# A change to a kernel

A Trainium2 kernel in raw Bass. Each change is traced through the code before it is run; then its result is given, and at the end why.

## The inputs

The reference program's inputs, by name, type and shape:

~~~text
x: float32 [8, 512, 256]
cond_8: float32 [8, 8]
L0_cond_skill_gate: float32 [8, 256, 1024]
L0_cond_skill_up: float32 [8, 256, 1024]
L0_cond_skill_down: float32 [8, 1024, 256]
L0_cond_shared_gate: float32 [256, 1024]
L0_cond_shared_up: float32 [256, 1024]
L0_cond_shared_down: float32 [1024, 256]
L1_cond_W_base: float32 [256, 256]
L1_cond_b_base: float32 [256]
L1_cond_As: float32 [8, 16, 256]
L1_cond_Bs: float32 [8, 256, 16]
~~~

## The kernel

This version passes the check below. Parts that the changes do not touch are left out, as marked.

~~~python
from contextlib import ExitStack
import concourse.bass as bass
from concourse import mybir
ALU = mybir.AluOpType
ACT = mybir.ActivationFunctionType
AX_X = mybir.AxisListType.X
F32 = mybir.dt.float32
F32R = mybir.dt.float32r
U32 = mybir.dt.uint32
P = 128
TOP_K = 2
MOE_SCALE = 1.0 / 12
LORA_SCALE = 32.0 / 16
GATE, UP = 0, 1
# ... lines 15 to 19 left out
PRODUCTS = [(0, A11, B11, True), (2, S1, T1, True), (3, S3, T3, True), (1, S2, T2, True),
            (0, A12, B21, False), (2, S4, B22, False), (3, A22, T4, False)]
NP = len(PRODUCTS)
BANKS = [0, 2, 3, 1]
def cond_resid_kernel(nc, x, cond, skill_gate, skill_up, skill_down, shared_gate, shared_up,
                      shared_down, w_base, b_base, lora_a, lora_b, out):
    B, S, H = x.shape
    E, _, I = skill_gate.shape
    R = lora_a.shape[1]
    HC = H // P
    IC = I // P
    PAIRS = IC // 2
    PW = 2 * P
    TT = S // P
    K = TOP_K * IC
    Q = B // 2
# ... lines 36 to 53 stand in the diff
        def sb(name, shape, dt=F32):
            return ctx.enter_context(nc.sbuf_tensor(name, shape, dt))
        def psum(name):
            return ctx.enter_context(nc.psum_tensor(name, [P, 512], F32))
        def sem(name):
            return ctx.enter_context(nc.semaphore(name))
        wide = sb("wide", [P, PAIRS, 2 * 2 * NP * P], F32R)
        sh_dn = sb("sh_dn", [P, 2 * PAIRS * 2 * H], F32R)
        xc = [sb(f"xc{n}", [P, 2 * NP * S], F32R) for n in range(2)]
        inner_s = [sb(f"inner_{n}", [P, 4, S], F32R) for n in ("hi", "lo")]
        raw01 = sb("raw01", [P, 2, 6 * PW])
        xbuf = sb("xbuf", [P, 12 * PW])
        post = sb("post", [P, 11 * S])
# ... lines 67 to 69 left out
        w_eff = sb("w_eff", [P, HC * H])
# ... lines 71 to 94 left out
        xt_dram = nc.dram_tensor("xt_scratch", [B, P, HC * S], F32, kind="Internal").ap()
        sh_dram = nc.dram_tensor("sh_scratch", [B, P, HC * S], F32, kind="Internal").ap()
        rights_dram = nc.dram_tensor("rights_scratch", [B - 1, P, 2 * NP * HS], F32, kind="Internal").ap()
        LO = 2 * NP * P
        def left(j, hl, part, n):
            at = hl * LO + (part * NP + n) * P
# ... lines 101 to 104 left out
        def left_c(hl, part, c):
            at = hl * LO + (part * NP + S1 + 2 * c) * P
            return wide[:, 0, at:at + 2 * P]
        def shared_down_of(hl, j, p, m):
            at = ((hl * PAIRS + j) * 2 + p) * H + m * P
            return sh_dn[:, at:at + P]
        def shared_down_pair(hl, j):
            at = (hl * PAIRS + j) * 2 * H
            return sh_dn[:, at:at + 2 * H]
        def right(q, hl, n):
            at = (hl * NP + n) * S
            return xc[q % 2][:, at:at + S]
        def xt(r, c):
            at = (r * HC + c) * S
# ... lines 119 to 128 left out
        s_tmp = stage[:, 1, :].rearrange("p (g n c) -> p g n c", g=2, n=4)
# ... lines 130 to 132 left out
        raw = [raw01[:, 0, :], raw01[:, 1, :], xbuf[:, 0:6 * PW], xbuf[:, 6 * PW:12 * PW]]
        def raw_gu(slot):
            return raw[slot][:, 0:4 * PW]
        def raw_dn(slot):
            return raw[slot][:, 4 * PW:6 * PW]
        def raw4(j):
            return raw[j % 2][:, 0:4 * PW].rearrange("p (g n c) -> p g n c", g=2, n=4)
# ... lines 140 to 156 stand in the diff
                return xc[0][:, 4096 + hl * 1024:4096 + (hl + 1) * 1024]
# ... lines 158 to 169 stand in the diff
            if n in (T1, T2, T3, T4):
                return sums_x(par, hl)[:, (n - T1) * HS:(n - T1 + 1) * HS]
            at = {B11: 0, B21: S, B22: S + HS}[n]
            return x_cur(par, hl)[:, at:at + HS]
        def x_cur(par, hl):
            return xc[0][:, par * 2048 + hl * 1024:par * 2048 + (hl + 1) * 1024]
        sums_1 = [x_cur(1, n) for n in range(2)]
        a_s = [xc[1][:, n * H:(n + 1) * H] for n in range(2)]
        bw_s = [xc[1][:, 512 + n * H:512 + (n + 1) * H] for n in range(2)]
        w_eff_s = [xc[1][:, 1024 + n * 512:1024 + (n + 1) * 512] for n in range(2)]
# ... lines 180 to 183 left out
        xf = post[:, 9 * S:11 * S]
# ... lines 185 to 200 left out
        raw_landed = [sem(f"raw_landed{j}") for j in range(PAIRS)]
# ... lines 202 to 208 left out
        xf_landed = sem("xf_landed")
        base_landed = sem("base_landed")
# ... lines 211 to 214 left out
        product_done = sem("product_done")
# ... lines 216 to 219 left out
        down_done = sem("down_done")
# ... lines 221 to 235 left out
        weights_hi = sem("weights_hi")
# ... lines 237 to 240 left out
        w_eff_hi = sem("w_eff_hi")
# ... lines 242 to 248 left out
        sh_inner_ready = sem("sh_inner_ready")
# ... lines 250 to 256 left out
        weights_ready = sem("weights_ready")
        x_ready = sem("x_ready")
# ... lines 259 to 265 left out
        w_eff_done = sem("w_eff_done")
        w_eff_ready = sem("w_eff_ready")
        o_ready = sem("o_ready")
        o_t_done = sem("o_t_done")
        ex_product = sem("ex_product")
        ex_copied = sem("ex_copied")
        ex_v_done = sem("ex_v_done")
        ex_u1_done = sem("ex_u1_done")
        ex_c_done = sem("ex_c_done")
        ex_c22_done = sem("ex_c22_done")
        ex_gelu = sem("ex_gelu")
        ex_mul = sem("ex_mul")
# ... lines 278 to 283 stand in the diff
        ex_t_ready = sem("ex_t_ready")
        ident_zero = sem("ident_zero")
# ... lines 286 to 291 left out
        base_ready = sem("base_ready")
# ... lines 293 to 305 left out
        def products(u, part, n):
            return 8 * PAIRS + NP * matrix_no(u, part) + n + 1
        def rights(q, n):
            return 4 if q == 0 else 4 + NP * (q - 1) + n
# ... lines 310 to 328 stand in the diff
            sg = shared_gate.rearrange("(c p) i -> p c i", p=P)
            su = shared_up.rearrange("(c p) i -> p c i", p=P)
            sd = shared_down.rearrange("(j c p) h -> j p c h", p=P, c=2)
            def load_gate_up(j):
                cols = slice(j * PW, (j + 1) * PW)
                sp.dma_start(raw_part(j % 2, GATE), sg[:, :, cols]).then_inc(sh_landed[j], 16)
                sp.dma_start(raw_part(j % 2, UP), su[:, :, cols]).then_inc(sh_landed[j], 16)
            def load_down(j):
                sp.dma_start(raw_dn(j % 2).rearrange("p (c h) -> p c h", c=2), sd[j]).then_inc(dn_landed[j], 16)
            def load_routed(b, s, pairs):
                e = sp.value_load(top_e[0:1, b, s:s + 1], min_val=0, max_val=E - 1)
                gate = sk_gate[bass.ds(e, 1)].rearrange("e p c i -> (e p) c i")
                up = sk_up[bass.ds(e, 1)].rearrange("e p c i -> (e p) c i")
                down = sk_down[bass.ds(e, 1)].rearrange("e j p c h -> (e j) p c h")
                for j in pairs:
                    if s > 0:
                        sp.wait_ge(weights_ready, b * (TOP_K * PAIRS) + j + 1)
                    else:
                        sp.wait_ge(weights_ready, b * (TOP_K * PAIRS) - PAIRS + j + 1)
# ... lines 348 to 356 stand in the diff
                    for g in range(4):
# ... lines 358 to 360 left out
            def store_xt(qn, r):
# ... lines 362 to 365 left out
                sp.dma_start(xt_dram[2 * qn + r], xbuf[:, r * 2 * S:(r + 1) * 2 * S]).then_inc(xt_stored[r], 16)
# ... lines 367 to 463 left out
            sp.dma_start(xf_first, xt_dram[1]).then_inc(x0_landed, 16)
            sp.wait_ge(ex_t_made, 2)
            fill_slot(3, gate0, up0, down0)
            sp.wait_ge(ex_t_ready, 2)
# ... lines 468 to 470 left out
            load_routed(0, 1, range(0, 2))
            def store_blocks(b):
                rows = out[b].rearrange("(a r t) h -> r t a h", r=32, t=TT)
                for m in range(HC):
                    sp.wait_ge(o_ready, b * 2 + m + 1)
                    for g in range(4):
                        h0 = m * P + 32 * g
                        sp.dma_start(rows[:, :, :, h0:h0 + 32],
                                     o_blk[32 * g:32 * (g + 1), m, :].rearrange("r (t a h) -> r t a h", t=TT, h=32))\
# ... lines 480 to 486 stand in the diff
                    sp.wait_ge(sh_stored, 16 * (B - 2))
# ... lines 488 to 490 left out
                    sp.dma_start(xf, xt_dram[b]).then_inc(xf_landed, 16)
# ... lines 492 to 501 left out
                    sp.wait_ge(sums_stored, 16)
# ... lines 503 to 523 stand in the diff
                row(i * 2 + 1, 1, False, False)
# ... lines 525 to 531 left out
        def _(pool):
# ... lines 533 to 571 left out
            for u in range(NU):
# ... lines 573 to 592 left out
                if q > 0:
                    c22(u, UP)
# ... lines 595 to 599 left out
                if u < PAIRS - 1:
                    pool.wait_ge(sh_landed[u + 1], 32)
# ... lines 602 to 613 stand in the diff
                G.tensor_tensor(s1, a21, a22, ALU.add).then_inc(ex_s1_made, 1)
                G.tensor_tensor(s3, a11, a21, ALU.subtract)
                pool.wait_ge(ex_s1_made, 2 * st + 1)
                G.tensor_tensor(s2, s1, a11, ALU.subtract).then_inc(ex_s1_made, 1)
                pool.wait_ge(ex_s1_made, 2 * st + 2)
                G.tensor_tensor(s4, a12, s2, ALU.subtract).then_inc(ex_s_made, 1)
            def ex_c22(b, n_s):
                st = seven_no(b, n_s)
                pool.wait_ge(ex_v_done, st + 1)
                pool.wait_ge(ex_u1_done, st + 1)
                for part in (GATE, UP):
                    half = slice(part * HS, (part + 1) * HS)
                    last = G.tensor_tensor(ex_v[:, half], ex_v[:, half], ex_u1[:, half], ALU.add)
                last.then_inc(ex_c22_done, 1)
            def row_sum(b):
                pool.wait_ge(base_landed, b * 16 + 16)
                for n in range(4):
                    part = slice(n * HS, (n + 1) * HS)
                    done = G.tensor_tensor(base[:, part], base[:, part], xf[:, part], ALU.add)
# ... lines 633 to 654 stand in the diff
            row(B - 1, False, True)
        @block.tensor
        def _(pe):
# ... lines 658 to 663 left out
            def output(j, part, t, bank):
# ... lines 665 to 667 left out
                last.then_inc(product_done, 1)
# ... lines 669 to 770 left out
            for u in range(1, NU):
# ... lines 772 to 776 left out
                else:
                    matrix(u, GATE)
                    shared_down_part(u - 1, 0)
                    matrix(u, UP)
                    shared_down_part(u - 1, 1)
            def project(par, k, dst, part):
                j, p = k % IC // 2, k % 2
                for c in range(HC):
                    last = product(dst[:], [ex_gu(hl, j, part, c, p) for hl in range(2)],
                                   [x_cur(par, hl)[:, c * S:(c + 1) * S] for hl in range(2)],
                                   c == 0, c == HC - 1)
                return last
# ... lines 789 to 799 stand in the diff
                    elif n == 3:
                        pe.wait_ge(gelu_done, whole(b, k, first))
                    elif n in (4, 5):
                        pe.wait_ge(ex_copied, 2 * st + n - 3)
                    else:
# ... lines 805 to 811 stand in the diff
            def down_chunk(k, first):
                return 1 - k % 2 if k // 2 in sevens_of(first) else k % 2
            def down(b, k, first):
                j, p = k % IC // 2, down_chunk(k, first)
                pe.wait_ge(inner_ready, b * K + k + 1)
                for m in range(HC):
                    last = product(ps_acc[m][:], [ex_dn(hl, j, p, m) for hl in range(2)],
                                   [v[:, k % 4, :] for v in inner_s], k == 0, k == K - 1)
                    if k == K - 1 and m < HC - 1:
                        last.then_inc(sum_done, 1)
                last.then_inc(down_done, 1)
# ... lines 823 to 884 left out
            def row(b, par, first, steps=range(K)):
                for k in steps:
# ... lines 887 to 901 left out
                    st = seventh(b, k, first)
# ... lines 903 to 951 left out
        def _(act):
            def take_hi(dst, src):
                return nc.scalar.copy(dst, src)
# ... lines 955 to 959 left out
            def split_sums(j):
                act.wait_ge(s_made, j + 1)
                act.wait_ge(product_done, 8 * (j + 1))
                take_hi(lefts(j, 0, slice(0, 2), S2, S1 + 1), s_tmp).then_inc(left_hi, 1)
# ... lines 964 to 970 left out
            def split_right(qn, n, src):
                if qn > 0 and n == B11:
                    if qn > 1:
                        act.wait_ge(product_done, products(PAIRS * (qn - 1) - 1, UP, NP - 1)
# ... lines 975 to 977 left out
                if qn > 0 and n in (B11, B21, B22):
                    act.wait_ge(xt_in, 4 * (qn - 1) + (3 if n == B11 else 4))
                    take_hi(both(right(qn, 0, n)), src).then_inc(right_hi, 1)
                else:
                    take_hi(right(qn, 0, n), src).then_inc(right_hi, 1)
# ... lines 983 to 995 stand in the diff
            act.wait_ge(ident_ready, 1)
            gelu_of(table[:], ident[:, 0:1])
            def inner_part(u, t):
# ... lines 999 to 1001 left out
                take_hi(inner_s[0][:, t, :], i_t[t]).then_inc(sh_inner_hi, 1)
            def gelu_block(u, t, bank):
                act.wait_ge(product_done, blocks(u, GATE, t))
# ... lines 1005 to 1007 left out
            def copy_out(u, part):
                m = matrix_no(u, part)
                for n, to, bank in ((0, u1, 0), (1, v57, 2)):
                    act.wait_ge(product_done, products(u, part, n))
# ... lines 1012 to 1126 left out
                        .then_inc(o_t_done, 1)
            def layer1_hi(b):
# ... lines 1129 to 1145 stand in the diff
                    if n == 0:
                        act.wait_ge(ex_mul, 3 * st)
                    nc.scalar.copy(to, ring[bank][:]).then_inc(ex_copied, 1)
            def ex_gelu_of(b, k, n_s, first):
                st = seven_no(b, n_s)
                act.wait_ge(ex_product, st * NP + 5)
                act.wait_ge(mul_done, whole(b, k, first))
                gelu_of(gelu[0][:, 0:HS], ring[0][:, 0:HS]).then_inc(ex_gelu, 1)
                act.wait_ge(ex_c_done, 2 * st + 1)
                gelu_of(gelu[0][:, HS:S], ex_c12[:, 0:HS]).then_inc(ex_gelu, 1)
                act.wait_ge(ex_c_done, 2 * st + 2)
                act.wait_ge(ex_c22_done, st + 1)
                gelu_of(gelu[1].rearrange("p (t n) -> p t n", t=2), ex_c2[:, :, 0:HS]).then_inc(ex_gelu, 1)
            def ex_inner_hi(b, k, n_s):
                st = seven_no(b, n_s)
                for i in range(2):
                    act.wait_ge(ex_mul, 3 * st + 2 + i)
                    act.wait_ge(down_done, b * K + k + i - 3)
                    take_hi(inner_s[0][:, k % 4 + i, :], inner[i]).then_inc(inner_hi, 1)
            def row(b, par, first, last):
# ... lines 1166 to 1187 stand in the diff
                    act.wait_ge(gate_done, whole(b, k, first) + 1)
                    if k < 2 and first:
                        act.wait_ge(sh_mul, 4 * (NU - 1) + k + 1)
                    elif k // 2 - 1 in sevens_of(first) or k < 2:
                        act.wait_ge(ex_mul, 3 * seventh(b, k, first))
                    else:
# ... lines 1194 to 1205 stand in the diff
                        if not first:
                            act.wait_ge(fold_done, b)
                        nc.scalar.activation(bw_s[0], b_t[:], ACT.Identity, scale=coef_now[:, par, TOP_K:TOP_K + 1])\
                            .then_inc(bw_hi, 1)
                    act.wait_ge(mul_done, whole(b, k, first) + 1)
                    if k >= 4 or not first:
                        act.wait_ge(down_done, b * K + k - 3)
                    else:
                        act.wait_ge(sh_down_done, 2 * NU - 1 + k // 2)
                    take_hi(inner_s[0][:, k % 4, :], inner[k % 2]).then_inc(inner_hi, 1)
# ... lines 1216 to 1223 stand in the diff
                    if first and k == CONST_STEP:
                        act.wait_ge(layer1_landed, 6 * 16)
# ... lines 1226 to 1238 stand in the diff
                row(i * 2 + 1, 1, False, False)
                row(i * 2 + 2, 0, False, False)
            row(B - 1, 1, False, True)
            for n, (c, cols) in enumerate(LAST_PARTS):
                act.wait_ge(x1_done, (B - 1) * 2 + n + 1)
                take_hi(x1_s[0][:, c, cols], x1[:, c * S:(c + 1) * S][:, cols]).then_inc(x1_hi, 1)
        @block.vector
        def _(dve):
            V = nc.vector
            def take_lo(dst, src, hi):
                return V.tensor_tensor(dst, src, hi.bitcast(F32), ALU.subtract)
# ... lines 1250 to 1253 left out
            def split_sums(j):
                dve.wait_ge(left_hi, LEFT_SUMS[j])
                take_lo(lefts(j, 1, slice(0, 2), S2, S1 + 1), s_tmp, lefts(j, 0, slice(0, 2), S2, S1 + 1))\
                    .then_inc(left_ready, 1)
            def split_shared_down(j):
                dve.wait_ge(sh_dn_hi, j + 1)
                take_lo(shared_down_pair(1, j), raw_dn(j % 2), shared_down_pair(0, j)).then_inc(sh_dn_ready, 1)
            def split_right(qn, n, src, done):
                dve.wait_ge(right_hi, done)
                if qn > 0 and n in (B11, B21, B22):
                    take_lo(both(right(qn, 1, n)), src, both(right(qn, 0, n))).then_inc(right_ready, 1)
                else:
                    take_lo(right(qn, 1, n), src, right(qn, 0, n)).then_inc(right_ready, 1)
            def turn_x(qn, r):
                dve.wait_ge(x_landed[r], 16 + 128 * qn)
                if qn > 1:
                    dve.wait_ge(right_hi, rights(qn - 1, NP))
                    dve.wait_ge(right_ready, rights(qn - 1, NP))
                dve.wait_ge(xt_stored[r], 16 * qn)
                blk = x_blk1 if qn == 1 and r == 1 else x_blk
                for c in range(HC):
                    V.transpose(xt(r, c), blk[:, c, :]).then_inc(xt_in, 1)
# ... lines 1276 to 1286 stand in the diff
                if u > 0:
                    dve.wait_ge(sh_inner_hi, 4 * (u - 1) + t + 1)
                V.tensor_tensor(i_t[t], g_t[t], ring[bank][:], ALU.mult).then_inc(sh_mul, 1)
            def sums(u, part):
                m = matrix_no(u, part)
                dve.wait_ge(product_done, products(u, part, 2))
                dve.wait_ge(copied, 2 * m + 2)
                V.tensor_tensor(v57, ring[3][:], v57, ALU.add).then_inc(v_done, 1)
                dve.wait_ge(product_done, products(u, part, 3))
                V.tensor_tensor(u1, ring[1][:], u1, ALU.add).then_inc(u1_done, 1)
            def off_diagonals(u, part):
                m = matrix_no(u, part)
                dve.wait_ge(u1_done, m + 1)
                for n in range(2):
                    to = (g_t if part == GATE else i_t)[1 + n]
                    dve.wait_ge(product_done, products(u, part, 5 + n))
# ... lines 1303 to 1463 left out
            def layer1_sum(b):
                dve.wait_ge(base_ready, b + 1)
                for m in range(HC):
                    if m < HC - 1:
                        dve.wait_ge(sum_done, b + 1)
                    else:
                        dve.wait_ge(down_done, b * K + K)
                    V.tensor_tensor(x1[:, m * S:(m + 1) * S], ps_acc[m][:], base[:, m * S:(m + 1) * S],
                                    ALU.add).then_inc(x1_done, 1)
            def layer1_lo(b):
                dve.wait_ge(x1_hi, b * 2 + 2)
                take_lo(x1_s[1], x1.rearrange("p (c s) -> p c s", c=HC), x1_s[0]).then_inc(x1_ready, 1)
            def turn_output(b):
# ... lines 1477 to 1485 stand in the diff
            def ex_seven(b, par, k, n_s):
                st = seven_no(b, n_s)
                s = k // IC
                dve.wait_ge(ex_product, st * NP + 3)
                dve.wait_ge(ex_copied, 2 * st + 2)
                V.tensor_tensor(ex_v, ring[3][:], ex_v, ALU.add).then_inc(ex_v_done, 1)
                dve.wait_ge(ex_product, st * NP + 4)
                V.tensor_tensor(ex_u1, ring[1][:], ex_u1, ALU.add).then_inc(ex_u1_done, 1)
                dve.wait_ge(ex_gelu, 3 * st + 1)
                dve.wait_ge(inner_ready, b * K + k)
                ex_inner(par, s, inner[0][:, 0:HS], gelu[0][:, 0:HS], ring[0][:, HS:S])
                dve.wait_ge(ex_product, st * NP + 6)
                dve.wait_ge(ex_u1_done, st + 1)
                V.tensor_tensor(ex_c12, ring[2][:], ex_u1, ALU.add).then_inc(ex_c_done, 1)
                dve.wait_ge(ex_product, st * NP + 7)
                V.tensor_tensor(ex_c21, ring[3][:], ex_u1, ALU.add).then_inc(ex_c_done, 1)
                dve.wait_ge(ex_gelu, 3 * st + 2)
                dve.wait_ge(ex_c_done, 2 * st + 1)
                ex_inner(par, s, inner[0][:, HS:S], gelu[0][:, HS:S], ex_c12[:, HS:S])
                dve.wait_ge(ex_gelu, 3 * st + 3)
                dve.wait_ge(ex_c_done, 2 * st + 2)
                dve.wait_ge(ex_mul, 3 * st + 2)
                ex_inner(par, s, inner[1].rearrange("p (t n) -> p t n", t=2),
                         gelu[1].rearrange("p (t n) -> p t n", t=2), ex_c2[:, :, HS:S])
                for i in range(2):
                    dve.wait_ge(inner_hi, b * K + k + i + 1)
                    take_lo(inner_s[1][:, k % 4 + i, :], inner[i], inner_s[0][:, k % 4 + i, :])                        .then_inc(inner_ready, 1)
            def row(b, par, first, last):
                split_at = SPLIT_FIRST if first else SPLIT_LATER
                sums_at = SUMS_FIRST if first else SUMS_LATER
                def split_pair(pr):
                    if pr < 2 * PAIRS:
# ... lines 1518 to 1527 stand in the diff
                    take_lo(x_cur(1 - par, 1)[:, cols], xf[:, cols], x_cur(1 - par, 0)[:, cols]).then_inc(x_ready, 1)
                for k in range(K):
                    s = k // IC
# ... lines 1531 to 1542 stand in the diff
                    if k % 2 == 0 and (k // 2 - 1 in sevens_of(first) or (k == 0 and not first)):
                        dve.wait_ge(inner_ready, b * K + k)
# ... lines 1545 to 1551 left out
                    V.scalar_tensor_tensor(out=inner[k % 2], in0=gelu[k % 2], scalar=coef_now[:, par, s:s + 1],
                                           in1=ring[2 + k % 2][:], op0=ALU.mult, op1=ALU.mult)\
                        .then_inc(mul_done, 1)
                    if k == L1_STEP + 1 and not first:
                        turn_output(b - 1)
# ... lines 1557 to 1563 stand in the diff
                        dve.wait_ge(bw_hi, b + 1)
                        V.scalar_tensor_tensor(out=bw_s[1], in0=b_t[:], scalar=coef_now[:, par, TOP_K:TOP_K + 1],
                                               in1=bw_s[0].bitcast(F32), op0=ALU.mult, op1=ALU.subtract)\
                            .then_inc(bw_ready, 1)
                    dve.wait_ge(inner_hi, b * K + k + 1)
                    take_lo(inner_s[1][:, k % 4, :], inner[k % 2], inner_s[0][:, k % 4, :])\
# ... lines 1570 to 1589 stand in the diff
                take_lo(x1_s[1][:, c, cols], x1[:, c * S:(c + 1) * S][:, cols], x1_s[0][:, c, cols])\
# ... lines 1591 to 1596 left out
            dve.wait_ge(base_ready, B)
            for c in range(HC):
                if c == 0:
                    dve.wait_ge(sum_done, B)
                else:
                    dve.wait_ge(down_done, B * K)
                for half in range(2):
                    cols = LAST_PARTS[2 * c + half][1]
# ... lines 1605 to 1634 left out
~~~

## The check

Each version is built for the chip and then run in the instruction-level simulator with its race detector on. The run must end, and the outputs must be finite and agree with the reference within bounds. A version can fail by a data race, a semaphore race, a deadlock, NaN or inf, wrong values, a read of memory that it has not written, or a refusal by the build. The simulator fills memory that was never written with NaN and refuses most reads of bytes that still belong to an earlier tile. The race detector takes semaphore waits and drains, with what follows from them, as order. Queue order serves between TensorE's matmuls and transposes, except in the row-tile case below; on another engine it does not order a compute instruction's write after an earlier compute instruction's read, whatever the distance. It also counts as data races, when nothing orders them, two engines on one PSUM bank and 32-partition quadrant, reads included; two matmuls from different row tiles of one tiling mode into one bank and quadrant; and two Pool instructions in which different Q7 cores both read or both write the same 16 partitions, the cores being counted from each operand's start partition. A wait on an engine's compute instruction covers its earlier compute instructions. Most reads of SBUF or PSUM bytes last written under another tensor's name are refused, padding included.

## Change 1, to the kernel above

~~~diff
--- before.py
+++ after.py
@@ -36,18 +36,20 @@
     NU = Q * PAIRS
     assert HC == 2 and TT == 4 and E * R == P and H == 256 and S == 512 and E == 8
     assert PAIRS == 4 and Q == 4
-    L1_STEP = 4
+    L1_STEP = 6
     CONST_STEP = 3
     BW_STEP = 5
     COEF_STEP = 13
-    FOLD_STEP = 8
-    W_EFF_STEP = 9
-    W_EFF_FIRST_STEP = 10
-    W_EFF_LO_STEP = 12
-    X_STEP = 8
+    FOLD_STEP = 12
+    W_EFF_STEP = 13
+    W_EFF_LO_STEP = 14
+    X_STEP = 12
+    X_FIRST_STEP = 6
+    X1_LO_STEP = 4
     TURN_STEP = 4
-    SEVEN = [1, 3, 5, 7]
-    FIRST_SEVEN = SEVEN[1:]
+    SEVEN = [1, 2, 4, 5, 7]
+    FIRST_SEVEN = SEVEN[2:]
+    WHOLE_FIRST = len(SEVEN) - len(FIRST_SEVEN)
     NS = len(SEVEN)
     HS = S // 2
     with ExitStack() as ctx:
@@ -140,17 +142,24 @@
         def raw_part(slot, part):
             return raw[slot][:, part * 2 * PW:(part + 1) * 2 * PW].rearrange("p (c i) -> p c i", c=HC)
         EX = 6 * PW
+        GROUP = 3 * PW
+        def groups(v):
+            return v.rearrange("p (g n) -> p g n", g=2)
+        def routed_part(slot, part):
+            return groups(raw[slot])[:, part, 0:2 * PW].rearrange("p (c i) -> p c i", c=HC)
         def ex_all(hl, j):
             return wide[:, j, hl * EX:(hl + 1) * EX]
-        def ex_gu_all(hl, j):
-            return wide[:, j, hl * EX:hl * EX + 4 * PW]
-        def ex_dn_all(hl, j):
-            return wide[:, j, hl * EX + 4 * PW:(hl + 1) * EX]
+        def gu_of(v):
+            return groups(v)[:, :, 0:2 * PW]
+        def dn_of(v):
+            return groups(v)[:, :, 2 * PW:GROUP]
+        def but_a21(v):
+            return groups(v)[:, :, P:GROUP]
         def ex_gu(hl, j, part, c, p):
-            at = hl * EX + (part * HC + c) * PW + p * P
+            at = hl * EX + part * GROUP + c * PW + p * P
             return wide[:, j, at:at + P]
         def ex_dn(hl, j, p, m):
-            at = hl * EX + 4 * PW + p * H + m * P
+            at = hl * EX + p * GROUP + 2 * PW + m * P
             return wide[:, j, at:at + P]
         def sums_x(par, hl):
             if par == 0:
@@ -158,12 +167,12 @@
             return sh_dn[:, 2048 + hl * 1024:2048 + (hl + 1) * 1024]
         def sums_x_all(par):
             return xc[0][:, 4096:6144] if par == 0 else sh_dn[:, 2048:4096]
-        def sums_w(n_s, hl):
-            at = 2048 + n_s % 2 * 2048 + hl * 1024
+        def sums_w(par, n_s, hl):
+            at = 2048 + (par + n_s) % 2 * 2048 + hl * 1024
             return xc[1][:, at:at + 1024].rearrange("p (g n c) -> p g n c", g=2, n=4)
-        def ex_left(n_s, hl, part, n):
+        def ex_left(par, n_s, hl, part, n):
             if n in (S1, S2, S3, S4):
-                return sums_w(n_s, hl)[:, part, n, :]
+                return sums_w(par, n_s, hl)[:, part, n, :]
             c, p = {A11: (0, 1), A12: (1, 1), A22: (1, 0)}[n]
             return ex_gu(hl, SEVEN[n_s] % PAIRS, part, c, p)
         def ex_right(par, hl, n):
@@ -278,6 +287,7 @@
         ex_s1_made = sem("ex_s1_made")
         ex_s_made = sem("ex_s_made")
         ex_s_hi = sem("ex_s_hi")
+        ex_s_split = sem("ex_s_split")
         ex_t1_made = sem("ex_t1_made")
         ex_t_made = sem("ex_t_made")
         ex_t_hi = sem("ex_t_hi")
@@ -310,19 +320,19 @@
         LEFT_BLOCKS = [3, 4, 6, 8]
         LEFT_SUMS = [5, 7, 9, 10]
         LAST_PARTS = [(c, slice(h * S // 2, (h + 1) * S // 2)) for c in range(2) for h in range(2)]
-        SPLIT_FIRST = {0: 2, 2: 3, 5: 4, 6: 5, 9: 6, 10: 7, 13: 8, 14: 9}
-        SPLIT_LATER = {1: 2, 4: 3, 6: 5, 9: 6, 10: 7, 13: 8, 14: 9}
-        SUMS_FIRST = {4: 1, 8: 2, 12: 3}
-        SUMS_LATER = {0: 0, 8: 2, 12: 3}
+        SPLIT_FIRST = {0: 2, 2: 3, 5: 4, 7: 5, 8: 6, 10: 7, 12: 8, 14: 9}
+        SPLIT_LATER = {1: 2, 2: 3, 6: 4, 7: 5, 8: 6, 10: 7, 12: 8, 14: 9}
+        SUMS_FIRST = {4: 2, 7: 3, 10: 4, 13: 5}
+        SUMS_LATER = {1: 1, 4: 2, 7: 3, 10: 4, 13: 5}
         def sevens_of(first):
             return FIRST_SEVEN if first else SEVEN
         def seventh(b, k, first):
-            return sum(2 * pr < k for pr in sevens_of(first)) + (0 if first else b * NS - 1)
+            return sum(2 * pr < k for pr in sevens_of(first)) + (0 if first else b * NS - WHOLE_FIRST)
         def whole(b, k, first):
             now = k - 2 * sum(2 * pr < k for pr in sevens_of(first))
-            return now if first else b * (K - 2 * NS) + 2 + now
+            return now if first else b * (K - 2 * NS) + 2 * WHOLE_FIRST + now
         def seven_no(b, n_s):
-            return b * NS + n_s - 1
+            return b * NS + n_s - WHOLE_FIRST
         block = ctx.enter_context(nc.Block())
         @block.sync
         def _(sp):
@@ -348,9 +358,9 @@
                     fill_slot(j, gate, up, down)
             def fill_slot(j, gate, up, down):
                 cols = slice(j * PW, (j + 1) * PW)
-                sp.dma_start(raw_part(j, GATE), gate[:, :, cols]).then_inc(raw_landed[j], 16)
-                sp.dma_start(raw_part(j, UP), up[:, :, cols]).then_inc(raw_landed[j], 16)
-                sp.dma_start(raw_dn(j).rearrange("p (c h) -> p c h", c=2), down[j]).then_inc(raw_landed[j], 16)
+                sp.dma_start(routed_part(j, GATE), gate[:, :, cols]).then_inc(raw_landed[j], 16)
+                sp.dma_start(routed_part(j, UP), up[:, :, cols]).then_inc(raw_landed[j], 16)
+                sp.dma_start(dn_of(raw[j]), down[j]).then_inc(raw_landed[j], 16)
             def load_x_blocks(b, blk):
                 rows = x[b].rearrange("(a r t) h -> r t a h", r=32, t=TT)
                 for c in range(HC):
@@ -480,7 +490,7 @@
                             .then_inc(out_landed, 16)
             def row(b, par, first, last):
                 if not first and not last:
-                    sp.wait_ge(ex_product, (b * NS - 1) * NP)
+                    sp.wait_ge(ex_product, (b * NS - WHOLE_FIRST) * NP)
                     load_rights(b, par)
                 if first:
                     sp.wait_ge(sh_mul, 4 * NU)
@@ -503,21 +513,28 @@
                     sp.wait_ge(sh_down_done, 2 * NU)
                     sp.dma_start(sums_x_all(1).bitcast(F32).rearrange("p (l n t) -> p l n t", l=2, n=4), sums_place)\
                         .then_inc(rights_landed, 16)
+                    tokens(b)
+                    load_routed(b, 1, range(2, PAIRS))
+                    load_routed(b + 1, 0, range(0, 2))
                 else:
+                    load_routed(b, 1, range(2, 3))
                     sp.wait_ge(x1_ready, b)
                     sp.wait_ge(sh_stored, 16 * B)
                     sp.dma_start(base, sh_dram[b]).then_inc(base_landed, 16)
-                load_routed(b, 1, range(2, PAIRS))
+                    load_routed(b, 1, range(3, 4))
+                    if not last:
+                        load_routed(b + 1, 0, range(0, 1))
+                    store_blocks(b - 1)
+                    if not last:
+                        load_routed(b + 1, 0, range(1, 2))
+                        tokens(b)
                 if not last:
-                    sp.wait_ge(base_ready, b + 1)
-                    sp.wait_ge(x_ready, b + 1)
-                    sp.dma_start(xf, xt_dram[b + 1]).then_inc(xf_landed, 16)
-                    load_routed(b + 1, 0, range(0, 1))
-                if not first:
-                    store_blocks(b - 1)
-                if not last:
-                    load_routed(b + 1, 0, range(1, PAIRS))
+                    load_routed(b + 1, 0, range(2, PAIRS))
                     load_routed(b + 1, 1, range(0, 2))
+            def tokens(b):
+                sp.wait_ge(base_ready, b + 1)
+                sp.wait_ge(x_ready, b + 1)
+                sp.dma_start(xf, xt_dram[b + 1]).then_inc(xf_landed, 16)
             row(0, 0, True, False)
             sp.wait_ge(rights_stored, 32 * (Q - 1))
             with sp.Fori(0, (B - 2) // 2) as i:
@@ -602,12 +619,13 @@
                     pool.wait_ge(left_hi, LEFT_SUMS[u])
                     pool.wait_ge(left_ready, LEFT_SUMS[u])
                     left_sums(u + 1)
-            def sums_of_weights(b, n_s):
+            def sums_of_weights(b, n_s, b_first=False):
                 s_, j = divmod(SEVEN[n_s], PAIRS)
                 st = seven_no(b, n_s)
                 pool.wait_ge(raw_landed[j], b * (48 * TOP_K) + 48 * (s_ + 1))
-                pool.wait_ge(weights_ready, b * (TOP_K * PAIRS) + (SEVEN[n_s - 1] + 1 if n_s else 0))
-                v = raw_gu(j).rearrange("p (g c i) -> p g c i", g=2, c=HC)
+                if not (b_first and SEVEN[n_s] == FIRST_SEVEN[0]):
+                    pool.wait_ge(ex_s_split, st)
+                v = gu_of(raw[j]).rearrange("p g (c i) -> p g c i", c=HC)
                 a11, a12 = v[:, :, 0, P:PW], v[:, :, 1, P:PW]
                 a21, a22 = v[:, :, 0, 0:P], v[:, :, 1, 0:P]
                 s1, s2, s3, s4 = (s_tmp[:, :, n, :] for n in (S1, S2, S3, S4))
@@ -633,22 +651,23 @@
                 done.then_inc(base_ready, 1)
             def row(b, first, last):
                 if first:
+                    row_sum(b)
                     pool.wait_ge(sh_stored, 16 * B)
-                    sums_of_weights(b, 1)
-                    row_sum(b)
-                    ex_c22(b, 1)
-                    sums_of_weights(b, 2)
+                    sums_of_weights(b, 2, True)
                 else:
-                    sums_of_weights(b, 1)
                     ex_c22(b, 0)
-                    row_sum(b)
                     sums_of_weights(b, 2)
                     ex_c22(b, 1)
                 sums_of_weights(b, 3)
+                sums_of_weights(b, 4)
                 ex_c22(b, 2)
+                if not first:
+                    row_sum(b)
+                ex_c22(b, 3)
                 if not last:
                     sums_of_weights(b + 1, 0)
-                ex_c22(b, 3)
+                    sums_of_weights(b + 1, 1)
+                ex_c22(b, 4)
             row(0, True, False)
             with pool.Fori(1, B - 1) as i:
                 row(i, False, False)
@@ -789,11 +808,13 @@
             def seven_products(b, par, k, n_s, first):
                 st = seven_no(b, n_s)
                 for n, (bank, a_, b_, opens) in enumerate(PRODUCTS):
-                    if n == 0:
+                    if n == 1 and first:
+                        pe.wait_ge(ex_t_ready, 1)
+                    if n < 4 and k // 2 - 1 in sevens_of(first):
+                        pe.wait_ge([ex_mul, ex_c_done, ex_c_done, ex_u1_done][n], [3 * st - 2, 2 * st - 1, 2 * st, st][n])
+                    elif n == 0:
                         pe.wait_ge(gelu_done, whole(b, k - 1, first))
                     elif n == 1:
-                        if first:
-                            pe.wait_ge(ex_t_ready, 1)
                         pe.wait_ge(mul_done, whole(b, k - 1, first))
                     elif n == 2:
                         pe.wait_ge(mul_done, whole(b, k, first))
@@ -805,7 +826,7 @@
                         pe.wait_ge(ex_v_done, st + 1)
                     for part in (GATE, UP):
                         last = product(ring[bank][:, part * HS:(part + 1) * HS],
-                                       [ex_left(n_s, hl, part, a_) for hl in range(2)],
+                                       [ex_left(par, n_s, hl, part, a_) for hl in range(2)],
                                        [ex_right(par, hl, b_) for hl in range(2)],
                                        opens and part == GATE, True, True)
                     last.then_inc(ex_product, 1)
@@ -983,13 +1004,16 @@
             def split_routed_gu(b, s, j, freed, count):
                 act.wait_ge(raw_landed[j], b * (48 * TOP_K) + 48 * (s + 1))
                 act.wait_ge(freed, count)
-                take_hi(ex_gu_all(0, j), raw_gu(j))
+                take_hi(gu_of(ex_all(0, j)), gu_of(raw[j]))
             def split_routed_dn(j):
-                take_hi(ex_dn_all(0, j), raw_dn(j)).then_inc(weights_hi, 1)
-            def split_routed(b, s, j, freed, count):
+                take_hi(dn_of(ex_all(0, j)), dn_of(raw[j])).then_inc(weights_hi, 1)
+            def split_routed(b, s, j, seven, freed, count):
                 act.wait_ge(raw_landed[j], b * (48 * TOP_K) + 48 * (s + 1))
                 act.wait_ge(freed, count)
-                take_hi(ex_all(0, j), raw[j]).then_inc(weights_hi, 1)
+                if seven:
+                    take_hi(but_a21(ex_all(0, j)), but_a21(raw[j])).then_inc(weights_hi, 1)
+                else:
+                    take_hi(ex_all(0, j), raw[j]).then_inc(weights_hi, 1)
             def split_sums_x(to, b):
                 act.wait_ge(ex_t_made, b + 1)
                 take_hi(to[0], t_tmp).then_inc(ex_t_hi, 1)
@@ -1129,17 +1153,18 @@
                 for c in range(HC):
                     act.wait_ge(x1_done, b * 2 + c + 1)
                     take_hi(x1_s[0][:, c, :], x1[:, c * S:(c + 1) * S]).then_inc(x1_hi, 1)
-            def split_sums_w(b, n_s):
+            def split_sums_w(b, par, n_s, b_first):
                 st = seven_no(b, n_s)
                 act.wait_ge(ex_s_made, st + 1)
-                act.wait_ge(ex_product, st * NP)
-                take_hi(sums_w(n_s, 0), s_tmp).then_inc(ex_s_hi, 1)
+                if not b_first or SEVEN[n_s] > FIRST_SEVEN[1]:
+                    act.wait_ge(ex_product, (st - 1) * NP)
+                take_hi(sums_w(par, n_s, 0), s_tmp).then_inc(ex_s_hi, 1)
             def ex_copy_out(b, n_s, first):
                 st = seven_no(b, n_s)
                 if first and SEVEN[n_s] == FIRST_SEVEN[0]:
                     act.wait_ge(turned_w, 1)
                     act.wait_ge(a_ready, 1)
-                elif n_s == 1:
+                elif SEVEN[n_s] == L1_STEP // 2 + 1:
                     act.wait_ge(o_ready, b * 2)
                 for n, to, bank in ((0, ex_u1, 0), (1, ex_v, 2)):
                     act.wait_ge(ex_product, st * NP + n + 1)
@@ -1166,22 +1191,35 @@
                 split_at = SPLIT_FIRST if first else SPLIT_LATER
                 sums_at = SUMS_FIRST if first else SUMS_LATER
                 def split_pair(pr):
+                    seven = pr % (2 * PAIRS) in sevens_of(first and pr < 2 * PAIRS)
                     if pr >= 2 * PAIRS:
                         if not last:
-                            split_routed(b + 1, 0, pr - 2 * PAIRS, down_done, b * K + 2 * pr - 6)
+                            split_routed(b + 1, 0, pr - 2 * PAIRS, seven, down_done, b * K + 2 * pr - 6)
                     elif pr >= PAIRS:
-                        split_routed(b, 1, pr - PAIRS, down_done, b * K + 2 * pr - 6)
+                        split_routed(b, 1, pr - PAIRS, seven, down_done, b * K + 2 * pr - 6)
                     elif first:
-                        split_routed(b, 0, pr, product_done, products(NU - PAIRS + pr, UP, NP - 1))
+                        split_routed(b, 0, pr, seven, product_done, products(NU - PAIRS + pr, UP, NP - 1))
                     else:
-                        split_routed(b, 0, pr, down_done, b * K + 2 * pr - 6)
+                        split_routed(b, 0, pr, seven, down_done, b * K + 2 * pr - 6)
+                def split_sums(n_s):
+                    if n_s < NS:
+                        split_sums_w(b, par, n_s, first)
+                    elif not last:
+                        split_sums_w(b + 1, 1 - par, n_s - NS, False)
+                def fold_hi():
+                    act.wait_ge(w_eff_done, b + 1)
+                    take_hi(w_eff_s[0], w_eff[:]).then_inc(w_eff_hi, 1)
                 for k in range(K):
                     if k // 2 in sevens_of(first):
                         if k % 2 == 0:
                             n_s = SEVEN.index(k // 2)
                             ex_copy_out(b, n_s, first)
+                            if k in sums_at:
+                                split_sums(sums_at[k])
                             if k in split_at:
                                 split_pair(split_at[k])
+                            if k == W_EFF_LO_STEP:
+                                fold_hi()
                             ex_gelu_of(b, k, n_s, first)
                             ex_inner_hi(b, k, n_s)
                         continue
@@ -1194,12 +1232,9 @@
                         act.wait_ge(mul_done, whole(b, k - 1, first))
                     gelu_of(gelu[k % 2], ring[k % 2][:]).then_inc(gelu_done, 1)
                     if k in sums_at:
-                        split_sums_w(b, sums_at[k])
+                        split_sums(sums_at[k])
                     if k in split_at:
                         split_pair(split_at[k])
-                    if k == W_EFF_LO_STEP:
-                        act.wait_ge(w_eff_done, b + 1)
-                        take_hi(w_eff_s[0], w_eff[:]).then_inc(w_eff_hi, 1)
                     if k == (BW_STEP if first else 0):
                         act.wait_ge(b_t_done, 1)
                         act.wait_ge(coef_ready, b + 1)
@@ -1216,8 +1251,6 @@
                     if k == 1 and not first:
                         layer1_hi(b - 1)
                     if k == L1_STEP and not first:
-                        split_sums_w(b, 1)
-                        split_pair(4)
                         add_bias(b - 1)
                     if first and k == 1:
                         acc0_to_stage(Q - 1)
@@ -1226,13 +1259,13 @@
                         act.wait_ge(product_done, products(NU - 1, UP, NP - 1))
                         act.wait_ge(rights_stored, 32 * (Q - 1))
                         take_hi(a_s[0], a_nat).then_inc(a_hi, 1)
-                    if k == X_STEP and not last:
+                    if k == (X_FIRST_STEP if first else X_STEP) and not last:
                         act.wait_ge(xf_landed, b * 16 + 32)
                         if first:
                             act.wait_ge(sums_stored, 16)
                             take_hi(x_cur(1, 0), xf).then_inc(x_hi, 1)
                         else:
-                            act.wait_ge(ex_product, (b * NS - 1) * NP)
+                            act.wait_ge(ex_product, (b * NS - WHOLE_FIRST) * NP)
                             take_hi(x_cur(1 - par, 0)[:, HS:S], xf[:, HS:S]).then_inc(x_hi, 1)
             row(0, 0, True, False)
             with act.Fori(0, (B - 2) // 2) as i:
@@ -1276,11 +1309,12 @@
             def split_sums_x(to, b):
                 dve.wait_ge(ex_t_hi, b + 1)
                 take_lo(to[1], t_tmp, to[0]).then_inc(ex_t_ready, 1)
-            def split_routed(b, s, j, sums_follow):
+            def split_routed(b, s, j, seven):
                 dve.wait_ge(weights_hi, b * (TOP_K * PAIRS) + PAIRS * s + j + 1)
-                last = take_lo(ex_all(1, j), raw[j], ex_all(0, j))
-                if not sums_follow:
-                    last.then_inc(weights_ready, 1)
+                if seven:
+                    take_lo(but_a21(ex_all(1, j)), but_a21(raw[j]), but_a21(ex_all(0, j))).then_inc(weights_ready, 1)
+                else:
+                    take_lo(ex_all(1, j), raw[j], ex_all(0, j)).then_inc(weights_ready, 1)
             def mul_block(u, t, bank):
                 dve.wait_ge(sh_gelu, nth(u, t))
                 dve.wait_ge(product_done, blocks(u, UP, t))
@@ -1477,9 +1511,9 @@
                 dve.wait_ge(out_landed, b * 128)
                 dve.wait_ge(o_t_done, b * 2 + 2)
                 V.transpose(stage[:, 0, :], post[:, 0:2 * S]).then_inc(o_ready, 2)
-            def split_sums_w(b, n_s):
+            def split_sums_w(b, par, n_s):
                 dve.wait_ge(ex_s_hi, seven_no(b, n_s) + 1)
-                take_lo(sums_w(n_s, 1), s_tmp, sums_w(n_s, 0)).then_inc(weights_ready, 1)
+                take_lo(sums_w(par, n_s, 1), s_tmp, sums_w(par, n_s, 0)).then_inc(ex_s_split, 1)
             def ex_inner(par, s, to, g, up):
                 V.scalar_tensor_tensor(out=to, in0=g, scalar=coef_now[:, par, s:s + 1], in1=up,
                                        op0=ALU.mult, op1=ALU.mult).then_inc(ex_mul, 1)
@@ -1518,10 +1552,18 @@
                         split_routed(b, pr // PAIRS, pr % PAIRS, pr in sevens_of(first))
                     elif not last:
                         split_routed(b + 1, 0, pr - 2 * PAIRS, pr - 2 * PAIRS in SEVEN)
+                def split_sums(n_s):
+                    if n_s < NS:
+                        split_sums_w(b, par, n_s)
+                    elif not last:
+                        split_sums_w(b + 1, 1 - par, n_s - NS)
                 def fold_sum():
                     dve.wait_ge(fold_done, b + 1)
                     dve.wait_ge(w_id_done, HC)
                     V.tensor_tensor(w_eff[:], ps_misc[0][:], w_id[:], ALU.add).then_inc(w_eff_done, 1)
+                def fold_lo():
+                    dve.wait_ge(w_eff_hi, b + 1)
+                    take_lo(w_eff_s[1], w_eff[:], w_eff_s[0]).then_inc(w_eff_ready, 1)
                 def rest_of_x():
                     dve.wait_ge(x_hi, b + 2)
                     cols = slice(0, 2 * S) if first else slice(HS, S)
@@ -1531,12 +1573,14 @@
                     if k // 2 in sevens_of(first):
                         if k % 2 == 0:
                             ex_seven(b, par, k, SEVEN.index(k // 2))
-                            if k == W_EFF_FIRST_STEP and first:
-                                fold_sum()
+                            if k == X1_LO_STEP and not first:
+                                layer1_lo(b - 1)
+                            if k in sums_at:
+                                split_sums(sums_at[k])
                             if k in split_at:
                                 split_pair(split_at[k])
-                            if k == 2:
-                                layer1_lo(b - 1)
+                            if k == W_EFF_LO_STEP:
+                                fold_lo()
                         continue
                     dve.wait_ge(gelu_done, whole(b, k, first) + 1)
                     dve.wait_ge(up_done, whole(b, k, first) + 1)
@@ -1557,7 +1601,7 @@
                     if k == 1 and not first:
                         layer1_sum(b - 1)
                     if k in sums_at:
-                        split_sums_w(b, sums_at[k])
+                        split_sums(sums_at[k])
                     if k in split_at:
                         split_pair(split_at[k])
                     if k == (BW_STEP if first else 0):
@@ -1570,20 +1614,14 @@
                         .then_inc(inner_ready, 1)
                     if first and k == 1:
                         acc1_to_stage(Q - 1)
-                    if k == L1_STEP and not first:
-                        split_sums_w(b, 1)
-                        split_pair(4)
                     if k == CONST_STEP and first:
                         layer1_constants()
-                    if k == X_STEP and not last:
+                    if k == (X_FIRST_STEP if first else X_STEP) and not last:
                         rest_of_x()
-                    if k == W_EFF_STEP and not first:
+                    if k == W_EFF_STEP:
                         fold_sum()
                     if k == COEF_STEP and not last:
                         V.tensor_copy(coef_now[:, 1 - par, :], coef[:, b + 1, :]).then_inc(coef_ready, 1)
-                    if k == W_EFF_LO_STEP:
-                        dve.wait_ge(w_eff_hi, b + 1)
-                        take_lo(w_eff_s[1], w_eff[:], w_eff_s[0]).then_inc(w_eff_ready, 1)
             def last_lo(n):
                 c, cols = LAST_PARTS[n]
                 dve.wait_ge(x1_hi, (B - 1) * 2 + n + 1)
~~~

### Trace

1. Hunks in diff order.
- Constants: L1_STEP 6, FOLD 12, W_EFF 13/14, X_STEP 12 (first row 6), X1_LO_STEP 4, SEVEN [1,2,4,5,7], FIRST_SEVEN [4,5,7], WHOLE_FIRST 2, NS 5.
- Layout: raw slots and `wide[:, j]` become two groups of 768 (two matrix chunks, one down chunk).
- `sums_w`/`ex_left` take `par`.
- New semaphore `ex_s_split`.
- New SPLIT/SUMS tables and counters.
- SP: `fill_slot` destinations, load order, `tokens`.
- Pool: `sums_of_weights` waits, `row` order.
- PE: waits for adjacent sevens.
- ACT: `but_a21` splits, sums waits, `fold_hi`, the `ex_copy_out` wait.
- DVE: every split increments `weights_ready`, and sums increment `ex_s_split`; `layer1_lo` and the fold move.

2. Counters. The first row has 3 sevens and 10 whole steps; later rows have 5 and 6. `whole` for row b starts at 6b+4, so b=1 gives 10, b=2 gives 16. `seventh` starts at 5b-2, so b=1 gives 3. `seven_no(0,2)=0`, `seven_no(0,4)=2`, `seven_no(1,0)=3`. These are consistent.

3. Layout. Does any reader see a wrong place? `routed_part` writes group `part`, columns 0:512; `dn_of` writes columns 512:768 with chunk c = group. `ex_gu` is at `part*768 + c*256 + p*128`, `ex_dn` at `p*768 + 512 + m*128`, below EX=1536. Pool's view (g, c, i) takes a21 at c=0, columns 0:128. `but_a21` drops exactly columns 0:128 of each group, which is A21. PRODUCTS names A11, S1, S3, S2, A12, S4, A22 and never A21, so the unsplit bytes are not read by a seven. Whole pairs go through `ex_all`. ACT uses `pr % 8 in sevens_of(first and pr < 8)`, DVE `pr in sevens_of(first)` or `pr-8 in SEVEN`; they agree for pr 8 (no) and 9 (yes). Operands are SBUF patterns with dim 0 the partitions, which the Trainium skill's SBUF page requires.

4. Slot reuse in `raw`. A load now waits only for the split's `weights_ready`, yet Pool also reads the slot. Is the sums' DVE step always before the split? Later rows: n_s 1 (pair 2) sums and split at k=1, in that order; n_s 2 (pair 4) 4 then 6; n_s 3 (pair 5) 7 and 7; n_s 4 (pair 7) 10 and 10, sums first in the seven branch; next row's pair 1 13 then 14. First row: 4/5, 7/7, 10/10, 13/14. DVE waits `ex_s_hi`, ACT waited `ex_s_made`, so Pool's reads precede. The same order makes `weights_ready` imply ready sums, with eight increments per row matching `b*8+j+1` and `b*8-4+j+1`.

5. `sums_w` slot. Index `(par+n_s)%2` has the parity of st since NS is odd. The previous user is st-2, finished at `ex_product` (st-1)*7, which is ACT's wait. First row st 0 and 1 skip it; that space is old shared rights, and ACT at k=3 already waited on the last shared product. st=2 waits for 7. `s_tmp`: Pool waits `ex_s_split >= st`, so all earlier hi/lo reads ended; st=0 is covered by `sh_stored` 16*B.

6. Adjacent sevens, PSUM. Products n=0..3 go to banks 0,2,3,1. The last readers of seven st-1 are: bank 0, first `ex_inner`, ex_mul 3st-2; bank 2, c12, ex_c_done 2st-1; bank 3, c21, 2st; bank 1, u1, ex_u1_done st. The list in the diff is exactly this. ACT's gelu read of bank 0 precedes that `ex_inner`. Next, `ex_u1` is overwritten by ACT after `ex_mul >= 3*st`; the third `ex_inner` waited for the third gelu, which waited `ex_c22_done`. Pool's c22 read is thus ordered before it.

7. Wide slots. `split_pair(pr)` waits down_done bK+2pr-6, both downs of pair pr-4. At seven steps, k=2 (pr 3) needs bK, k=8 (6) bK+6, k=10 (7) bK+8, k=14 (9) bK+12. Each equals the second wait of `ex_inner_hi` at that k, `bK+k+1-3`, so nothing stricter is added in count, though it comes before the gelus. PE's down placement is left out; its seven products themselves never wait on those gelus.

8. Pool against ACT/DVE, middle row. Pool: c22(0) k=2; sums 2 needs `ex_s_split` 5b (DVE k=1); c22(1) k=4; ACT k=4 needs `ex_s_made` 5b+1, already issued before c22(1). sums 3 needs 5b+1 (DVE k=4); sums 4 needs 5b+2 (DVE k=7) and slot 3 of (b,1), loaded after x1_ready b (DVE k=4). c22(2) k=8, row_sum, c22(3) k=10. sums(b+1,0) needs the DVE split at k=10; sums(b+1,1) needs the one at k=13 and slot 2, freed at k=8; then c22(4), k=14. ACT and DVE reach k=13 before k=14, so no circle.

9. SP, middle row. Slot 2 waits split k=1; x1_ready k=4; slot 3 k=2; next slot 0 k=6; store after turn_output k=7; slot 1 k=7; tokens wait base_ready, Pool near k=8; slots 2,3 k=8 and 10; (b+1,1) slots 0,1 k=12 and 14. Users come later: ACT xf at k=12, pair 6 at k=8, pair 7 at k=10, pair 8 at k=12. First row: tokens first, base_ready 1 is Pool's first act, so xf_landed 32 can arrive for k=6. The last row skips the guarded parts.

10. Post buffers. Sevens at k=2 and 4 use `ex_u1`, `ex_v` before `add_bias` at k=6; ACT at k=6 waits `ex_mul 3*seventh` since pair 2 is a seven. The seven at k=8 waits `o_ready` 2b, as SEVEN[2]=4 is L1_STEP//2+1. `layer1_lo` moves to k=4, after a second seven; previously it already followed the k=2 seven, which writes the same scratch names. Its consumer is the layer at k=6.

11. Fold. FOLD 12 and W_EFF 13 are whole steps in all rows; DVE adds at 13, ACT hi at 14 (seven branch) and DVE lo at 14 after it. TURN_STEP 4 is a seven in later rows; its use is left out, and `turned_w` appears only in the first row's branch.

12. `row_sum(0)` now comes before `sh_stored` and the first sums. It reads `xf` after only `base_landed`. Does that imply xf landed? The SP lines between the xf load and `sums_stored` are left out. In the passing code nothing printed in Pool waits on `xf_landed` either; the removed predecessors waited on `sh_stored`, `raw_landed[3]` and `weights_ready` 2. The deciding lines are unseen, so this stays a risk, not a finding.

13. Weighing: no printed line fails. The riskiest visible access is the next load of `raw[j]` against Pool's reads, closed by sums preceding splits on DVE (`ex_s_hi` wait). The residual doubt is step 12, a possible data race. The forecast is a pass.

Verdict before the run: it passes the check (chance of passing: 70 in 100).

### Result

The version failed with a data race.

~~~text
RaceCondition: Single-core race (core 0)
READ(post) without proper synchronization with prior op WRITE(post) that updates xf_landed to 16, but this READ only waited on xf_landed >= 0. The prior op is SDMA packets on HWDGE queue of SP (qSPDynamicHW) engines 0,1,2,3,4,5,6,7,8,9,10,11,12,13,14,15 (#116 on engine 0).
Prior Instruction I-287 :  SP DMACopy wait:S[sh_inner_ready]>=64 out=[dt.float32@post_set+4608:[[5632, 128], [1, 1024]]] in=[dt.float32@xt_scratch_set:[[1024, 128], [1, 1024]]] queue=qSPDynamicHW mode=Copy oob_is_err=True cce_op=AluOpType.bypass single_packet=False ant_dge_precooked=True  update:S[xf_landed]+=16
Current Instruction I-1229 :  PL TensorTensor wait:S[base_landed]>=16 out=[dt.float32@post_set+2560:[[5632, 128], [1, 256]]] in=[dt.float32@post_set+2560:[[5632, 128], [1, 256]], dt.float32@post_set+4608:[[5632, 128], [1, 256]]] op=AluOpType.add 
~~~

## Trying a fix

Step 12 raised this doubt. The current instruction I-1229 is the first add of `row_sum(0)`, reading `xf` (`post` from 9 * 512 = 4608). It waited only on `base_landed`; I-287's write raises `xf_landed` to 16. The add needs `xf_landed` at `b * 16 + 16` in every row.

~~~diff
--- before.py
+++ after.py
@@ -645,4 +645,5 @@
                 last.then_inc(ex_c22_done, 1)
             def row_sum(b):
+                pool.wait_ge(xf_landed, b * 16 + 16)
                 pool.wait_ge(base_landed, b * 16 + 16)
                 for n in range(4):
~~~

Row b's tokens are load number b + 1 into `xf`, so 16b + 16 covers them. The next load waits for `base_ready` b + 1, which follows this wait on Pool, so no uncounted increment races it and no circle forms: `tokens(b)` fetches row b + 1 only. The early `row_sum(0)` stays in place. The remaining risk is a second fault, hidden so far, in the reordered steps whose neighbours are left out. Chance of passing: 77 in 100.

The patched version passed the check.

The run confirms that the missing wait was the whole fault the check could see; the patched version was not run on a chip. The patch cures the fault and gives up no part of the change. In rows after the first the order already held, through ACT's wait for `b * 16 + 32` one row earlier, so there the wait only repeats it. It could also stand in Pool's `if first:` branch, before `row_sum(b)`.

## Why change 1 failed

The rule is that the full increment of a DMA's own semaphore shows that its data landed. The Trainium skill's page on DMA says that sharing a queue does not order completions. Before the change, the wait for `sh_stored` and those of `sums_of_weights(b, 1)` on `raw_landed[3]` and `weights_ready` stood in front of the call, and one of them likely carried the order through lines left out. A chip has the same missing order, so stale data could be summed into the base.

The trace in hindsight. Step 12 reached the place and asked the right question: "Does that imply xf landed?" It then left it as "a risk, not a finding", and step 13 forecast a pass. Step 13's "no printed line fails" is false: the first add of `row_sum(0)` is printed, and it is the read that raced. Step 12 compared the missing wait with the passing code, although the same sentence lists the waits that stood in front of the call there and no longer do.

The printed code was enough to make this the likeliest fault, though not to prove it, since SP's lines around the load of `xf`, among them the load of `base`, are left out. The load of `xf` is issued inside SP's first row, and the printed ACT wait for `b * 16 + 32` concerns the next load, which itself follows `base_ready`. A wait on `xf_landed` in lines left out, with a chain from it to the add, could have closed the question.

Step 9 took "base_ready 1 is Pool's first act" as help for `tokens` without asking what that first act reads. The recounted sums, split and `down_done` numbers of steps 4 and 7 hold.

To carry over. When a call is moved ahead of other work on its engine, list every operand it reads that a DMA wrote, and find for each what still precedes the call and shows that the DMA landed, most often a wait on that DMA's semaphore, or a chain from it. A wait on a sibling DMA's semaphore does not serve where that DMA was issued before the first one; it serves where that DMA was itself issued after a wait that shows the first one landed.
